# A change to a kernel

A Trainium2 kernel in raw Bass. Each change is traced through the code before it is run; then its result is given, and at the end why.

## The inputs

From the reference program:

~~~python
kernel_name = 'mk_xattn_ffn_d2_seqx_r8_51dac0'
~~~

The reference program's inputs, by name, type and shape:

~~~text
x: float32 [128, 64, 128]
ctx_1024: float32 [128, 64, 128]
L0_xattn_Wq: float32 [128, 128]
L0_xattn_bq: float32 [128]
L0_xattn_Wk: float32 [128, 128]
L0_xattn_bk: float32 [128]
L0_xattn_Wv: float32 [128, 128]
L0_xattn_bv: float32 [128]
L0_xattn_Wo: float32 [128, 128]
L0_xattn_bo: float32 [128]
L0_xattn_Wg: float32 [128, 1]
L0_xattn_ln_q_g: float32 [128]
L0_xattn_ln_q_b: float32 [128]
L0_xattn_ln_kv_g: float32 [128]
L0_xattn_ln_kv_b: float32 [128]
L0_xattn_ln_o_g: float32 [128]
L0_xattn_ln_o_b: float32 [128]
L0_ffn_w1_w: float32 [512, 128]
L0_ffn_w1_s: float32 [512]
L0_ffn_w2_w: float32 [512, 128]
L0_ffn_w2_s: float32 [512]
L0_ffn_h1_w: float32 [512, 512]
L0_ffn_h1_s: float32 [512]
L0_ffn_h2_w: float32 [512, 512]
L0_ffn_h2_s: float32 [512]
L0_ffn_w3_w: float32 [128, 512]
L0_ffn_w3_s: float32 [128]
L1_xattn_w_q: float32 [128, 128]
L1_xattn_b_q: float32 [128]
L1_xattn_w_k: float32 [128, 128]
L1_xattn_b_k: float32 [128]
L1_xattn_w_v: float32 [128, 128]
L1_xattn_b_v: float32 [128]
L1_xattn_w_o: float32 [128, 128]
L1_xattn_b_o: float32 [128]
L1_ffn_W1: float32 [128, 512]
L1_ffn_b1: float32 [512]
L1_ffn_W2: float32 [512, 128]
L1_ffn_b2: float32 [128]
~~~

## The kernel

This version passes the check below. Parts that the changes do not touch are left out, as marked.

~~~python
from contextlib import ExitStack
import concourse.bass as bass
from concourse import mybir
ALU = mybir.AluOpType
ACT = mybir.ActivationFunctionType
AX = mybir.AxisListType
F32 = mybir.dt.float32
F32R = mybir.dt.float32r
BF16 = mybir.dt.bfloat16
I32 = mybir.dt.int32
P = 128
EPS = 1e-5
HEADS = 16
HEAD_DIM = 8
SEQ = 64
PER_TILE = P // SEQ
PAIRS = HEADS // 2
PAIR_COLS = 32
UNROLL = 4
UNIT_TILES = 2
UNIT = UNIT_TILES * P
GROUPS = 4
SETS = HEADS // GROUPS
PARTS = 3
def wait(eng, sem, count):
    if isinstance(count, int) and count <= 0:
        return
    eng.wait_ge(sem, count)
def span(i, width):
    return slice(i * width, (i + 1) * width) if isinstance(i, int) else bass.ds(i * width, width)
class Steps:
    def __init__(self, total, lead, lag, unroll):
        self.total, self.first, self.last, self.unroll = total, -lead, total + lag, unroll
# ... lines 34 to 43 left out
    def on(self, i):
        return not isinstance(i, int) or 0 <= i < self.total
CHUNK_TILES = 4
CHUNK = CHUNK_TILES * P
class Front:
    def __init__(self, nc, ctx, name, slots):
        def sb(part, shape, dt=F32):
            return ctx.enter_context(nc.sbuf_tensor(f"{name}_{part}", shape, dt))
        def sem(part):
            return ctx.enter_context(nc.semaphore(f"{name}_{part}"))
        self.slots = slots
        self.stats = sb("stats", [P, slots, CHUNK_TILES, 6])
        self.moments = sb("moments", [P, slots, CHUNK_TILES, 2])
        self.spread = sb("spread", [P, slots, CHUNK_TILES])
        self.rstd = sb("rstd", [P, slots, CHUNK_TILES])
        self.normed = sb("normed", [P, slots, CHUNK_TILES, P])
        self.x_hi, self.x_lo = sb("x_hi", [P, slots, CHUNK], F32R), sb("x_lo", [P, slots, CHUNK], F32R)
        self.stats_chain = sem("stats_chain")
        self.spread_ready = sem("spread_ready")
        self.rstd_ready = sem("rstd_ready")
        self.norm_ready = sem("norm_ready")
        self.in_t_done = sem("in_t_done")
# ... lines 66 to 74 stand in the diff
def front_moments(nc, t, front, dve, i, s):
    for k in range(CHUNK_TILES):
        last = nc.vector.bn_aggr(front.moments[:, s, k, :], front.stats[:, s, k, :])
    last.then_inc(front.stats_chain, 1)
def front_spread(nc, t, front, dve, i, s):
    dve.wait_ge(front.stats_chain, 2 * i + 2)
    wait(dve, front.rstd_ready, i + 1 - front.slots)
    nc.vector.tensor_scalar(front.spread[:, s, :], front.moments[:, s, :, 1], EPS, None, ALU.add).then_inc(front.spread_ready, 1)
def front_power(nc, t, front, pool, i, s):
    pool.wait_ge(front.spread_ready, i + 1)
# ... lines 85 to 95 stand in the diff
    pe.wait_ge(front.norm_ready, i + 1)
    wait(pe, front.x_lo_ready, i)
    for k in range(CHUNK_TILES):
        last = nc.tensor.transpose(bank[:, k * P:(k + 1) * P], front.normed[:, s, k, :], t.ident[:, :])
    last.then_inc(front.in_t_done, 1)
def front_take_in(nc, t, front, act, i, s, bank):
    act.wait_ge(front.in_t_done, i + 1)
    wait(act, front.up_done, 4 * (i + 1 - front.slots))
    nc.scalar.activation(front.x_hi[:, s, :], bank, ACT.Copy).then_inc(front.x_hi_ready, 1)
def front_split_in(nc, t, front, dve, i, s, bank):
    dve.wait_ge(front.x_hi_ready, i + 1)
    nc.vector.tensor_tensor(front.x_lo[:, s, :], bank, front.x_hi[:, s, :].bitcast(F32), ALU.subtract).then_inc(front.x_lo_ready, 1)
COLS = {name: n for n, name in enumerate(("bq", "bk", "bv", "ln_q_g", "ln_q_b", "ln_kv_g", "ln_kv_b", "b_q", "b_k", "b_v", "Wg"))}
FF_GROUPS, FF0_GROUPS = 13, 11
FF_FIRST = 3
FF_RAW_TILE = 12
# ... lines 112 to 119 stand in the diff
        def sem(part):
            return ctx.enter_context(nc.semaphore(f"open_{part}"))
        self.wide = scratch[:, 0:3, :]
        self.ps = ps
        self.piece_row = ctx.enter_context(nc.sbuf_tensor("piece_row", [P, PER_TILE], F32))
        self.sums = ctx.enter_context(nc.sbuf_tensor("open_sums", [P, 2], F32))
# ... lines 126 to 138 left out
    first, last = (t.load_steps + [t.tiles])[n:n + 2]
    eng.dma_start(t.x[:, first * P:last * P], t.x_in[:, first * P:last * P]).then_inc(t.tiles_loaded[n], 16)
def open_scalar(nc, t, a, op, act):
    act.dma_start(t.cols[:, :], a["cols"]).then_inc(op.cols_loaded, 16)
# ... lines 143 to 156 left out
def split_weights_hi(nc, t, op, act, j):
    for g in SPLIT_STEPS.get(j, ()):
        act.wait_ge(op.ff_loaded[0 if g < FF_FIRST else 1], 16)
        nc.scalar.activation(t.w_hi[:, g, :], raw_weights(t, g), ACT.Copy).then_inc(op.hi_taken, 1)
def split_weights_lo(nc, t, op, dve, j):
    for g in SPLIT_STEPS.get(j, ()):
        dve.wait_ge(op.hi_taken, g + 1)
        nc.vector.tensor_tensor(t.w_lo[:, g, :], raw_weights(t, g), t.w_hi[:, g, :].bitcast(F32), ALU.subtract).then_inc(op.lo_taken, 1)
def open_gpsimd(nc, t, op, pool):
    nc.gpsimd.memset(t.ident[:, :], 0.0).then_inc(op.zeros_ready, 1)
# ... lines 167 to 177 left out
        last = engine.memset(t.v_by_head[b * SEQ:(b + 1) * SEQ, slots, :, c0:c0 + 1], 1.0)
# ... lines 179 to 183 left out
def open_tensor(nc, t, op, pe):
# ... lines 185 to 190 left out
    nc.tensor.matmul(op.ps[:, 3:4], op.wide[:, 2, :], t.cols[:, c["Wg"]:c["Wg"] + 1], start=True, stop=True).then_inc(op.bias_done, 1)
# ... lines 192 to 200 left out
        last = nc.tensor.matmul(op.ps[:, span(n, P)], op.wide[:, n, :], t.wa[:, n, 3, :], start=True, stop=True)
# ... lines 202 to 208 left out
        last = nc.vector.tensor_reduce(out=t.later[:, n:n + 1], in_=row_of[:, :, n + 1:, :], op=ALU.add, axis=AX.XYZ)
# ... lines 210 to 215 left out
def open_weights(nc, t, op, dve):
# ... lines 217 to 224 left out
    nc.vector.tensor_scalar(t.gate_nb[:, :], op.ps[:, 3:4], -1.0, None, ALU.mult).then_inc(op.chain, 1)
# ... lines 226 to 237 left out
def open_rows(nc, t, op, dve):
# ... lines 239 to 242 left out
    for n in range(2):
        nc.vector.tensor_tensor(t.rows[:, n, :], t.rows[:, n, :], op.ps[:, span(n, P)], ALU.add)
def attention(nc, t, a, layer, front):
    gated = layer == 0
    T = t.tiles
    N = T // UNIT_TILES
    wq, wk, wv, wo = (t.wa[:, layer, n, :] for n in range(4))
    NORMS = 2 if gated else 1
# ... lines 251 to 256 stand in the diff
        return min(count, N)
    def landed(i, slots, copies):
        return 16 * copies * (i // slots + 1)
    with ExitStack() as ctx:
        def sb(name, shape, dt=F32):
            return ctx.enter_context(nc.sbuf_tensor(f"{name}{layer}", shape, dt))
        def psum(name, n=1):
            return ctx.enter_context(nc.psum_tensor(f"{name}{layer}", [P, 512 * n], F32))
        def sem(name):
            return ctx.enter_context(nc.semaphore(f"{name}{layer}"))
        stats = sb("stats", [P, UNROLL, NORMS, UNIT_TILES, 6])
        moments = sb("moments", [P, UNROLL, NORMS, UNIT_TILES, 2])
        spread = sb("spread", [P, UNROLL, NORMS, UNIT_TILES])
        rstd = sb("rstd", [P, UNROLL, NORMS, UNIT_TILES])
        normed = sb("normed", [P, 2, NORMS, UNIT_TILES, P])
        turned = sb("turned", [P, TURNED, NORMS, UNIT])
# ... lines 273 to 279 left out
        prob_t = sb("prob_t", [P, 2, GROUPS, UNIT_TILES, SETS, SEQ])
        av = sb("av", [P, GROUPS, P])
        rden = sb("rden", [P, HEADS, PER_TILE])
        heads_out = sb("heads_out", [P, PER_TILE, P])
        out_t = sb("out_t", [P, UNIT])
        ctx_in = sb("ctx_in", [P, CTX, UNIT_TILES, P])
        if gated:
# ... lines 287 to 289 left out
            y_stats = sb("y_stats", [P, 2, UNIT_TILES, 6])
            y_moments = sb("y_moments", [P, UNROLL, UNIT_TILES, 2])
            y_spread = sb("y_spread", [P, 2, UNIT_TILES])
            y_scale = sb("y_scale", [P, UNROLL, UNIT_TILES])
            y_gain = sb("y_gain", [P, 2, UNIT_TILES, P])
        ps_w = psum("ps_w", GROUPS)
        ps_av = psum("ps_av")
        ps_mid = psum("ps_mid")
        ps_turn = psum("ps_turn")
        ps_y = psum("ps_y")
        ctx_landed = [sem(f"ctx_landed{s}_") for s in range(CTX)]
        stats_chain = sem("stats_chain")
        moments_ready = sem("moments_ready")
        pool_chain = sem("pool_chain")
        rstd_ready = sem("rstd_ready")
        normed_ready = sem("normed_ready")
        in_t_done = sem("in_t_done")
# ... lines 307 to 318 left out
        exp_done = sem("exp_done")
# ... lines 320 to 329 left out
        if gated:
# ... lines 331 to 340 left out
            lo_largest = sem("lo_largest")
            lo_row_ready = sem("lo_row_ready")
# ... lines 343 to 347 left out
        with nc.Block() as block:
            @block.tensor
            def _(pe):
                def half_step(turned_unit, turned_half, unit, half):
                    i = turned_unit
                    if on(i):
                        wait(pe, shift_landed[i % 2], landed(i, 2, PER_TILE))
                        wait(pe, top_ready, 2 * min(i + 2, N - 1) + turned_half + 1)
                        wait(pe, exp_done, 2 * (i - 1) + turned_half + 1)
# ... lines 357 to 361 left out
                    if on(unit):
# ... lines 363 to 365 left out
                        wait(pe, exp_done, 2 * (unit - 3) + half + 1)
                    for k in range(UNIT_TILES):
                        for b in range(PER_TILE):
                            at = slice((PER_TILE * k + b) * SEQ, (PER_TILE * k + b + 1) * SEQ)
                            for g in range(GROUPS):
                                rows = slice(32 * g, 32 * (g + 1))
                                out = ps_w[b * SEQ:(b + 1) * SEQ, g * 512 + k * 256:g * 512 + (k + 1) * 256]
                                if g // 2 == half and on(unit):
                                    score = nc.tensor.matmul(out, qk_t[rows, unit % QKT, 0, at], qk_sets[rows, unit % UNROLL, :, 1, at],
                                                             start=True, stop=True)
                                if g // 2 == turned_half and on(i):
                                    shifted = nc.tensor.matmul(out, qk_t[rows, i % QKT, 1, at], qk_sets[rows, i % UNROLL, :, 0, at],
                                                               start=False, stop=k == UNIT_TILES - 1)
                    if on(i):
                        shifted.then_inc(shifted_done, 1)
# ... lines 381 to 388 stand in the diff
                        for n in range(NORMS):
                            for k in range(UNIT_TILES):
# ... lines 391 to 396 stand in the diff
                    half_step(j - 2, 0, j, 1)
                    lead(j, 0)
                    i = j - 3
                    if on(i):
                        wait(pe, exp_done, 2 * (i + 1))
# ... lines 402 to 404 left out
                        for k in range(UNIT_TILES):
                            for g in range(GROUPS):
# ... lines 407 to 420 left out
                    if on(i):
# ... lines 422 to 430 left out
                        nc.tensor.matmul(ps_mid[:, UNIT:2 * UNIT], wk, from_ctx, start=True, stop=True).then_inc(qk_done, 1)
# ... lines 432 to 438 left out
                    if on(i):
# ... lines 440 to 442 left out
                        nc.tensor.transpose(ps_turn[:, 0:P], top_parts[:, i % 2, :, :, :].rearrange("p g c m -> p (g c m)"),
                                            t.ident[:, :]).then_inc(top_turned, 1)
# ... lines 445 to 460 left out
                    if on(i):
# ... lines 462 to 464 left out
                        if gated:
                            for k in range(UNIT_TILES):
                                last = nc.tensor.matmul(ps_mid[:, UNIT + k:UNIT + k + 1], turned[:, i % TURNED, 0, k * P:(k + 1) * P],
                                                        t.gate_col[:, :], start=True, stop=True)
                            last.then_inc(gate_done, 1)
                        for k in range(UNIT_TILES):
                            last = nc.tensor.matmul(ps_mid[:, k * P:(k + 1) * P], from_ctx[:, k * P:(k + 1) * P], wv, start=True, stop=True)
# ... lines 472 to 474 left out
                    if j == N + 2:
                        wait(pe, exp_done, 2 * N)
                        front_turn_in(nc, t, front, pe, 0, 0, ps_w[:, 0:CHUNK])
                if gated:
# ... lines 479 to 490 stand in the diff
                    wait(act, shifted_done, 2 * i + half + 1)
                    wait(act, pv_done, i - 1)
                    nc.scalar.activation(prob_t[:, i % 2, 2 * half:2 * half + 2, :, :, :].rearrange("p g k m q -> p (g k m q)"),
# ... lines 494 to 505 stand in the diff
                        exps(j - 2, 0)
                    i = j - 3
# ... lines 508 to 512 left out
                    if on(i):
                        act.wait_ge(heads_t_done, i + 1)
                        wait(act, y_done, i)
                        nc.scalar.activation(out_t[:, :].rearrange("p (k b q) -> p b k q", k=UNIT_TILES, b=PER_TILE),
                                             ps_turn[:, 0:UNIT].rearrange("p (b k q) -> p b k q", k=UNIT_TILES, b=PER_TILE),
# ... lines 518 to 536 left out
                    if on(i):
                        act.wait_ge(top_turned, i + 1)
                        nc.scalar.activation(rounded[:, 0, :], ps_turn[:, 0:P], ACT.Copy, scale=-1.0).then_inc(top_split, 1)
# ... lines 540 to 573 left out
                    if gated and j in LO_STEPS:
                        if j == N - 4:
                            act.wait_ge(normed_ready, N)
# ... lines 577 to 581 left out
                    if j == N + 2:
                        front_take_in(nc, t, front, act, 0, 0, ps_w[:, 0:CHUNK])
# ... lines 584 to 587 left out
                for j in range(-5, N + 5):
                    step(j)
            @block.gpsimd
            def _(pool):
                def step(j):
# ... lines 593 to 602 stand in the diff
                                last = nc.gpsimd.tensor_scalar(normed[:, i % 2, n, k, :], src, moments[:, s, n, k, 0:1],
# ... lines 604 to 626 stand in the diff
                    if gated and on(i):
                        pool.wait_ge(y_spread_ready, i + 1)
# ... lines 629 to 638 left out
                        nc.gpsimd.tensor_tensor(t.x[:, span(i, UNIT)], y_gain[:, i % 2, :, :].rearrange("p k d -> p (k d)"),
                                                t.x[:, span(i, UNIT)], ALU.add).then_inc(x_done, 1)
                    if j == N:
# ... lines 642 to 649 left out
            def _(dve):
                def highest(i, half):
                    wait(dve, scores_done, 2 * i + half + 1)
                    wait(dve, top_turned, i - 1)
                    nc.vector.tensor_reduce(out=top[:, i % 2, half, :], in_=bank_pair(half).rearrange("p (a q) -> p a q", q=SEQ),
                                            op=ALU.max, axis=AX.X).then_inc(top_ready, 1)
                def step(j):
# ... lines 657 to 659 left out
                    if gated and on(i):
                        dve.wait_ge(y_chain, 2 * i + 1)
                        for k in range(UNIT_TILES):
# ... lines 663 to 675 stand in the diff
                                last = nc.vector.bn_stats(stats[:, s, n, k, :], src)
                        last.then_inc(stats_chain, 1)
                    i = j - 5
                    if gated and on(i):
# ... lines 680 to 682 left out
                        nc.vector.scalar_tensor_tensor(out=y_spread[:, i % 2, :], in0=gate_sq[:, span(i, UNIT_TILES)], scalar=EPS,
                                                       in1=y_moments[:, i % UNROLL, :, 1], op0=ALU.mult, op1=ALU.add).then_inc(y_spread_ready, 1)
                        wait(dve, x_done, i - 1)
                        for k in range(UNIT_TILES):
                            last = nc.vector.scalar_tensor_tensor(out=y_gain[:, i % 2, k, :], in0=y[:, i % UNROLL, k, :],
                                                                  scalar=y_moments[:, i % UNROLL, k, 0:1],
# ... lines 689 to 697 stand in the diff
                        last.then_inc(moments_ready, 1)
                    if on(j + 1):
                        highest(j + 1, 0)
                    i = j
                    if on(i):
                        dve.wait_ge(top_split, 5 * i + 2)
                        nc.vector.scalar_tensor_tensor(out=rest[:, :], in0=rounded[:, 0, :], scalar=t.later[:, 0:1],
                                                       in1=ps_turn[:, 0:P], op0=ALU.mult, op1=ALU.add).then_inc(top_split, 1)
# ... lines 706 to 711 left out
                    if on(i):
# ... lines 713 to 718 left out
                        else:
                            dve.wait_ge(biased, i + 1)
                            nc.vector.tensor_tensor(t.x[:, span(i, UNIT)], ps_y[:, 0:UNIT], t.x[:, span(i, UNIT)], ALU.add).then_inc(y_taken, 1)
# ... lines 722 to 736 left out
                    if gated and on(i):
                        dve.wait_ge(y_taken, i + 1)
                        wait(dve, y_chain, 2 * i)
                        for k in range(UNIT_TILES):
                            last = nc.vector.bn_stats(y_stats[:, i % 2, k, :], y[:, i % UNROLL, k, :])
                        last.then_inc(y_chain, 1)
                    if j == N:
                        wait(dve, x_done if gated else y_taken, 2)
                        front_measure(nc, t, front, dve, 0, 0)
                        front_moments(nc, t, front, dve, 0, 0)
                        front_spread(nc, t, front, dve, 0, 0)
                    if j == N + 1:
                        front_normalise(nc, t, front, dve, 0, 0)
# ... lines 750 to 764 stand in the diff
                                last = nc.vector.tensor_scalar(normed[:, i % 2, n, k, :], src, moments[:, i % UNROLL, n, k, 0:1],
                                                               rstd[:, i % UNROLL, n, k:k + 1], ALU.subtract, ALU.mult)
                        last.then_inc(normed_ready, 1)
                    if gated:
                        if j == 0:
                            dve.wait_ge(op.zeros_ready, op.LATE_ZEROS)
                            value_ones(nc.vector, t, slice(FIRST_SLOTS, UNROLL)).then_inc(op.chain, 1)
# ... lines 772 to 777 left out
                for j in range(-5, N + 5):
# ... lines 779 to 784 left out
            def _(sp):
                def load_ctx(i):
# ... lines 787 to 789 left out
                    if gated:
                        wait(sp, normed_ready, i + 1 - CTX)
                        sp.dma_start(ctx_in[:, s, :, :].rearrange("p k d -> p (k d)"), t.ctx_in[:, span(i, UNIT)]).then_inc(ctx_landed[s], 16)
                    else:
                        wait(sp, v_done, i + 1 - CTX)
                        wait(sp, qk_done, i + 1 - CTX)
                        sp.dma_start(ctx_in[:, s, :, :].rearrange("p k d -> p (k d)"),
                                     t.ctx_t[:, span(i, UNIT)]).then_inc(ctx_landed[s], 16)
# ... lines 798 to 820 left out
                for j in range(-8, N + 5):
                    step(j)
def split_products(nc, out, w_hi, w_lo, x_hi, x_lo, first, last):
    if w_lo is not None:
        nc.tensor.matmul(out, w_lo, x_hi, start=first, stop=False)
    nc.tensor.matmul(out, w_hi, x_lo, start=first and w_lo is None, stop=False)
    return nc.tensor.matmul(out, w_hi, x_hi, start=False, stop=last)
def gated_feed_forward(nc, t, front):
    N = t.tiles // CHUNK_TILES
    steps = Steps(N, lead=2, lag=2, unroll=1)
# ... lines 831 to 836 stand in the diff
            return ctx.enter_context(nc.sbuf_tensor(f"g_{name}", shape, dt))
        def psum(name, n=1):
            return ctx.enter_context(nc.psum_tensor(f"g_{name}", [P, 512 * n], F32))
        def sem(name):
            return ctx.enter_context(nc.semaphore(f"g_{name}"))
        h = sb("h", [P, 2, CHUNK])
        silu = sb("silu", [P, 2, CHUNK])
        h_hi = [sb(f"h_hi{n}", [P, 4, CHUNK], F32R) for n in range(LEVELS)]
        h_lo = [sb(f"h_lo{n}", [P, 4, CHUNK], F32R) for n in range(LEVELS)]
        out_t = sb("out_t", [P, CHUNK])
        ps = psum("ps", 6)
        ps_in = psum("ps_in")
        ps_out = psum("ps_out")
        done = [front.up_done, sem("done1"), sem("done2")]
        silu_ready = sem("silu_ready")
        act_ready = [sem(f"act_ready{n}") for n in range(LEVELS)]
        hi_ready = [sem(f"hi_ready{n}") for n in range(LEVELS)]
        lo_ready = [sem(f"lo_ready{n}") for n in range(LEVELS)]
        out_done = sem("out_done")
        out_taken = sem("out_taken")
        back_done = sem("back_done")
        x_done = sem("x_done")
        def bank(n):
            return ps[:, n * 512:(n + 1) * 512]
        def pair(o):
            return (4, 0, 2, 4)[o]
        with nc.Block() as block:
            @block.tensor
            def _(pe):
                def program(with_lo):
                    def w(g, cols):
                        return t.w_hi[:, g, cols], t.w_lo[:, g, cols] if with_lo else None
                    def up(i, outputs):
                        if not on(i):
                            return
                        pe.wait_ge(front.x_lo_ready, i + 1)
                        for o in outputs:
                            wait(pe, *((act_ready[0], 4 * i), (act_ready[1], 4 * i - 2),
                                       (act_ready[1], 4 * i), (act_ready[0], 4 * i + 1))[o])
                            for g in range(2):
                                last = split_products(nc, bank(pair(o) + g), *w(g, slice(o * P, (o + 1) * P)),
# ... lines 878 to 898 left out
                    def down(i):
                        if not on(i):
                            return
                        final = isinstance(i, int) and i + 1 >= N
# ... lines 903 to 905 left out
                        for c in range(4):
                            if final:
                                wait(pe, lo_ready[LEVELS - 1], 4 * i + c + 1)
                            last = split_products(nc, ps_out[:, :], *w(10, slice(c * P, (c + 1) * P)),
                                                  h_hi[LEVELS - 1][:, c, :], h_lo[LEVELS - 1][:, c, :], c == 0, c == 3)
                        last.then_inc(out_done, 1)
                    def turn_back(i):
                        if on(i):
                            pe.wait_ge(out_taken, i + 1)
                            for k in range(CHUNK_TILES):
# ... lines 916 to 922 stand in the diff
                        down(j - 1)
                        up(j + 1, (2, 3))
# ... lines 925 to 934 stand in the diff
                    if not on(i):
                        return
                    for o in range(4):
                        wait(act, done[level], 4 * i + o + 1)
                        wait(act, lo_ready[level], 4 * i + o - 1)
                        if o < 2:
                            if level == 1:
                                wait(act, lo_ready[2], 4 * i)
                            elif isinstance(i, int) and i + 1 >= N:
# ... lines 944 to 976 left out
                def step(j, u):
                    if ahead(j + 1):
                        front_take_in(nc, t, front, act, j + 1, 0, ps_in[:, :])
                    hidden(j, 1)
                    silu_stage(j + 1, after=j - 1)
                    hidden(j, 2)
                steps.run(act, step)
# ... lines 984 to 990 stand in the diff
            def _(dve):
                def split_lo(i, level, o):
# ... lines 993 to 1006 left out
                def residual(i):
                    if on(i):
                        dve.wait_ge(back_done, i + 1)
                        nc.vector.tensor_tensor(t.x[:, span(i, CHUNK)], ps_out[:, :], t.x[:, span(i, CHUNK)], ALU.add).then_inc(x_done, 1)
                def step(j, u):
                    if ahead(j + 1):
# ... lines 1013 to 1021 stand in the diff
                        for o in range(1, 4):
                            split_lo(j, 1, o)
                    product_stage(j + 1)
# ... lines 1025 to 1030 stand in the diff
                steps.run(dve, step)
def plain_feed_forward(nc, t, front):
    N = t.tiles // CHUNK_TILES
    steps = Steps(N, lead=3, lag=3, unroll=2)
    on = steps.on
    def ahead(i):
        return on(i) and not (isinstance(i, int) and i == 0)
    with ExitStack() as ctx:
        def sb(name, shape, dt=F32):
            return ctx.enter_context(nc.sbuf_tensor(f"p_{name}", shape, dt))
        def psum(name, n=1):
            return ctx.enter_context(nc.psum_tensor(f"p_{name}", [P, 512 * n], F32))
        def sem(name):
            return ctx.enter_context(nc.semaphore(f"p_{name}"))
        h = sb("h", [P, 4, CHUNK])
        h_hi, h_lo = sb("h_hi", [P, 2, 4, CHUNK], F32R), sb("h_lo", [P, 2, 4, CHUNK], F32R)
        out_t = sb("out_t", [P, 2, CHUNK])
        ps = psum("ps", 4)
        ps_in = psum("ps_in")
        ps_out = psum("ps_out", 2)
        ps_back = psum("ps_back")
        up_done = front.up_done
        h_ready = sem("h_ready")
        hi_ready = sem("hi_ready")
        lo_ready = sem("lo_ready")
# ... lines 1056 to 1061 left out
            return of[:, n * 512:(n + 1) * 512]
        with nc.Block() as block:
# ... lines 1064 to 1070 stand in the diff
                            wait(pe, h_ready, 4 * (j - 1) + o + 1)
                            last = split_products(nc, bank(ps, o), t.w_hi[:, FF0_GROUPS, cols], t.w_lo[:, FF0_GROUPS, cols],
                                                  front.x_hi[:, u, :], front.x_lo[:, u, :], True, True)
                            last.then_inc(up_done, 1)
                    if ahead(j + 1):
                        front_turn_in(nc, t, front, pe, j + 1, 1 - u, ps_in)
                    i, s = j - 1, 1 - u
                    if on(i):
                        wait(pe, lo_ready, 4 * i + 4)
                        wait(pe, out_taken, i - 1)
                        for c in range(4):
                            cols = slice(c * P, (c + 1) * P)
                            last = split_products(nc, bank(ps_out, s), t.w_hi[:, FF0_GROUPS + 1, cols], t.w_lo[:, FF0_GROUPS + 1, cols],
# ... lines 1084 to 1094 left out
            def _(act):
                def step(j, u):
# ... lines 1097 to 1103 left out
                    for o in range(5):
                        if on(j) and o < 4:
                            wait(act, up_done, 4 * j + o + 1)
                            wait(act, lo_ready, 4 * j + o - 3)
                            nc.scalar.activation(h[:, o, :], bank(ps, o), ACT.Relu, bias=t.b1[:, o:o + 1]).then_inc(h_ready, 1)
# ... lines 1109 to 1121 left out
            def _(dve):
# ... lines 1123 to 1126 left out
                def step(j, u):
                    i, s = j - 3, 1 - u
                    if on(i):
                        dve.wait_ge(back_done, i + 1)
                        nc.vector.tensor_tensor(t.x[:, span(i, CHUNK)], ps_back[:, :], t.x[:, span(i, CHUNK)], ALU.add).then_inc(x_done, 1)
# ... lines 1132 to 1152 left out
            def _(sp):
# ... lines 1154 to 1156 left out
                sp.wait_ge(stored, 16 * N)
class Tensors:
    pass
def two_layer_xattn_ffn(nc, a, out):
    with ExitStack() as ctx:
        def sb(name, shape, dt=F32):
            return ctx.enter_context(nc.sbuf_tensor(name, shape, dt))
# ... lines 1164 to 1169 left out
        t.ctx_in = a["ctx"]
        t.ident = sb("ident", [P, P])
# ... lines 1172 to 1177 left out
        t.qk_sets = sb("qk_sets", [P, UNROLL, SETS, 2, UNIT])
        t.shift = sb("shift", [P, 2, GROUPS * P], BF16)
        t.v_by_head = sb("v_by_head", [P, UNROLL, UNIT_TILES * HEADS, PAIR_COLS])
        t.wa = sb("wa", [P, 2, 4, P])
        t.qk_bias = sb("qk_bias", [P, 2, 2])
        t.rows = sb("rows", [P, 4, P])
        t.bias_row, t.ln_o_g, t.ln_o_b = t.rows[:, 0:2, :], t.rows[:, 2, :], t.rows[:, 3, :]
        t.gate_col = sb("gate_col", [P, 1])
        t.gate_nb = sb("gate_nb", [P, 1])
        t.w_hi = sb("w_hi", [P, FF_GROUPS, 512], F32R)
# ... lines 1188 to 1193 stand in the diff
        t.cols = sb("cols", [P, a["cols"].shape[1]])
        n = len(COLS)
        t.s = t.cols[:, n:n + 16].rearrange("p (n o) -> p n o", o=4)
        t.s3, t.b1, t.b2 = t.cols[:, n + 16:n + 17], t.cols[:, n + 17:n + 21], t.cols[:, n + 21:n + 22]
# ... lines 1198 to 1248 left out
~~~

## The check

Each version is built for the chip and then run in the instruction-level simulator with its race detector on. The run must end, and the outputs must be finite and agree with the reference within bounds. A version can fail by a data race, a semaphore race, a deadlock, NaN or inf, wrong values, a read of memory that it has not written, or a refusal by the build. The simulator fills memory that was never written with NaN and refuses most reads of bytes that still belong to an earlier tile.

## Change 1, to the kernel above

~~~diff
--- before.py
+++ after.py
@@ -66,9 +66,10 @@
         self.x_hi_ready = sem("x_hi_ready")
         self.x_lo_ready = sem("x_lo_ready")
         self.up_done = sem("up_done")
-def front_measure(nc, t, front, dve, i, s):
+def front_measure(nc, t, front, dve, i, s, chunk=None):
+    chunk = i if chunk is None else chunk
     for k in range(CHUNK_TILES):
-        last = nc.vector.bn_stats(front.stats[:, s, k, :], t.x[:, span(i * CHUNK_TILES + k, P)])
+        last = nc.vector.bn_stats(front.stats[:, s, k, :], t.x[:, span(chunk * CHUNK_TILES + k, P)])
     last.then_inc(front.stats_chain, 1)
     dve.wait_ge(front.stats_chain, 2 * i + 1)
     wait(dve, front.norm_ready, i + 1 - front.slots)
@@ -85,11 +86,12 @@
     wait(pool, front.norm_ready, i + 1 - front.slots)
     nc.gpsimd.tensor_tensor(front.rstd[:, s, :], front.spread[:, s, :], t.minus_half[:, 0:CHUNK_TILES],
                             ALU.pow).then_inc(front.rstd_ready, 1)
-def front_normalise(nc, t, front, dve, i, s):
+def front_normalise(nc, t, front, dve, i, s, chunk=None):
+    chunk = i if chunk is None else chunk
     dve.wait_ge(front.rstd_ready, i + 1)
     wait(dve, front.in_t_done, i + 1 - front.slots)
     for k in range(CHUNK_TILES):
-        last = nc.vector.tensor_scalar(front.normed[:, s, k, :], t.x[:, span(i * CHUNK_TILES + k, P)],
+        last = nc.vector.tensor_scalar(front.normed[:, s, k, :], t.x[:, span(chunk * CHUNK_TILES + k, P)],
                                        front.moments[:, s, k, 0:1], front.rstd[:, s, k:k + 1], ALU.subtract, ALU.mult)
     last.then_inc(front.norm_ready, 1)
 def front_turn_in(nc, t, front, pe, i, s, bank):
@@ -112,8 +114,8 @@
 SPLIT_STEPS = {-2: range(0, 7), **{j: range(j + 4, j + 5) for j in range(3, 9)}}
 LATE_GROUPS = 7
 EARLY_UNITS = 3
-FILL = ({(-3, 0): 5, (-1, 1): 6, (1, 0): 2, (1, 1): 6},
-        {(-3, 0): 12, (-2, 0): 2, (-1, 1): 8, (0, 0): 2, (1, 0): 2, (1, 1): 6})
+FILL = ({(-3, 0): 4, (-2, 0): 2, (-1, 0): 2, (-1, 1): 13, (0, 1): 8, (1, 0): 2, (1, 1): 6},
+        {(-3, 0): 4, (-2, 0): 2, (-1, 0): 2, (-1, 1): 8, (0, 0): 2, (1, 0): 2, (1, 1): 6})
 FIRST_SLOTS = 2
 class Opening:
     def __init__(self, nc, ctx, scratch, ps):
@@ -251,6 +253,7 @@
     SEQS = UNIT_TILES * PER_TILE
     LO_STEPS = {N - 4: (0,), N - 3: (1,), N - 2: (2,), N - 1: (3,), N: (4, 5), N + 1: (6, 7)}
     TURNED, CTX, QKT = 3, 5, 5
+    READY = 0 if gated else 2
     def on(i):
         return 0 <= i < N
     def upto(count):
@@ -381,8 +384,8 @@
                     if on(unit):
                         score.then_inc(scores_done, 1)
                 def turn_in(i, j):
-                    if on(i):
-                        pe.wait_ge(normed_ready, i + 1)
+                    if on(i) and i >= READY:
+                        pe.wait_ge(normed_ready, i + 1 - READY)
                         wait(pe, turned_taken, i)
                         wait(pe, out_t_ready, j - 3)
                         wait(pe, top_split, 5 * upto(j + 1) - 2)
@@ -391,6 +394,14 @@
                                 last = nc.tensor.transpose(ps_turn[:, (2 * n + k) * P:(2 * n + k + 1) * P],
                                                            normed[:, i % 2, n, k, :], t.ident[:, :])
                         last.then_inc(in_t_done, 1)
+                def first_products(outputs):
+                    pe.wait_ge(front.x_lo_ready, 1)
+                    pe.wait_ge(exp_done, 2 * N)
+                    for o in outputs:
+                        cols = slice(o * P, (o + 1) * P)
+                        last = split_products(nc, ps_w[:, o * 512:(o + 1) * 512], t.w_hi[:, FF0_GROUPS, cols], t.w_lo[:, FF0_GROUPS, cols],
+                                              front.x_hi[:, 0, :], front.x_lo[:, 0, :], True, True)
+                        last.then_inc(front.up_done, 1)
                 def lead(j, place):
                     keep_streaming(nc, t, ps_av[:, :], FILL[layer].get((j, place), 0))
                 def step(j):
@@ -479,12 +490,14 @@
                     open_tensor(nc, t, op, pe)
                 for j in range(-5, N + 5):
                     step(j)
+                    if not gated and j >= N + 3:
+                        first_products((0, 1) if j == N + 3 else (2, 3))
                     if gated and j == N + 3:
-                        pe.wait_ge(lo_largest, 1)
-                        nc.tensor.transpose(ps_mid[0:1, 0:P], t.lo_max[:, :], t.ident[:, :]).then_inc(lo_row_ready, 1)
+                        pe.wait_ge(lo_largest, 2)
+                        nc.tensor.transpose(ps_mid[0:1, 0:P], t.lo_none[:, :], t.ident[:, :]).then_inc(lo_row_ready, 1)
                 if gated:
-                    pe.wait_ge(lo_largest, 2)
-                    t.lo_bits = pe.value_load(t.lo_bits_row[0:1, 0:1].bitcast(I32))
+                    pe.wait_ge(lo_largest, 3)
+                    t.lows_absent = pe.value_load(t.lo_bits_row[0:1, 0:1].bitcast(I32))
             @block.scalar
             def _(act):
                 def exps(i, half):
@@ -494,12 +507,14 @@
                                          bank_pair(half), ACT.Exp).then_inc(exp_done, 1)
                 def take_turned(i):
                     if on(i):
-                        act.wait_ge(in_t_done, i + 1)
+                        if i >= READY:
+                            act.wait_ge(in_t_done, i + 1 - READY)
+                        at = 0 if i >= READY else i * UNIT
                         wait(act, qk_done, i + 1 - TURNED)
                         wait(act, v_done, i + 1 - TURNED)
                         if gated:
                             wait(act, gate_done, i + 1 - TURNED)
-                        nc.scalar.activation(turned[:, i % TURNED, :, :].rearrange("p n k -> p (n k)"), ps_turn[:, 0:NORMS * UNIT],
+                        nc.scalar.activation(turned[:, i % TURNED, :, :].rearrange("p n k -> p (n k)"), ps_turn[:, at:at + NORMS * UNIT],
                                              ACT.Copy).then_inc(turned_taken, 1)
                 def step(j):
                     if on(j - 2):
@@ -593,10 +608,10 @@
                     i = j + 4
                     if on(i) and i >= EARLY_UNITS:
                         s = i % UNROLL
-                        pool.wait_ge(rstd_ready, i + 1)
+                        pool.wait_ge(rstd_ready, i + 1 - READY)
                         if i == EARLY_UNITS:
-                            pool.wait_ge(normed_ready, EARLY_UNITS)
-                        wait(pool, in_t_done, i - 1)
+                            pool.wait_ge(normed_ready, EARLY_UNITS - READY)
+                        wait(pool, in_t_done, i - 1 - READY)
                         for n in range(NORMS):
                             for k in range(UNIT_TILES):
                                 src = ctx_in[:, i % CTX, k, :] if n else t.x[:, span(i * UNIT_TILES + k, P)]
@@ -604,23 +619,23 @@
                                                                rstd[:, s, n, k:k + 1], ALU.subtract, ALU.mult)
                         last.then_inc(normed_ready, 1)
                     i = j + 5
-                    if on(i):
+                    if on(i) and i >= READY:
                         s = i % UNROLL
-                        pool.wait_ge(moments_ready, i + 1)
-                        wait(pool, normed_ready, i - 3)
+                        pool.wait_ge(moments_ready, i + 1 - READY)
+                        wait(pool, normed_ready, i - 3 - READY)
                         if gated:
                             nc.gpsimd.tensor_scalar(spread[:, s, 0, :], moments[:, s, 0, :, 1], 1.0 + EPS, EPS * EPS, ALU.mult, ALU.add)
                             nc.gpsimd.tensor_scalar(spread[:, s, 1, :], moments[:, s, 1, :, 1], 1.0, EPS, ALU.mult, ALU.add).then_inc(pool_chain, 1)
                         else:
                             nc.gpsimd.tensor_scalar(spread[:, s, 0, :], moments[:, s, 0, :, 1], 1.0, EPS, ALU.mult, ALU.add).then_inc(pool_chain, 1)
-                        pool.wait_ge(pool_chain, i + 1)
+                        pool.wait_ge(pool_chain, i + 1 - READY)
                         nc.gpsimd.tensor_tensor(rstd[:, s, :, :], spread[:, s, :, :],
                                                 t.minus_half[:, 0:NORMS * UNIT_TILES].rearrange("p (n k) -> p n k", n=NORMS),
                                                 ALU.pow).then_inc(rstd_ready, 1)
                     if gated and j == 0:
                         pool.wait_ge(op.l1_loaded, 32)
                     if on(j):
-                        wait(pool, normed_ready, j + 1)
+                        wait(pool, normed_ready, j + 1 - READY)
                         rows = t.x[:, span(j, UNIT)].rearrange("p (k d) -> p k d", d=P)
                         nc.gpsimd.tensor_tensor(rows, rows, closing_row.unsqueeze(1).to_broadcast([P, UNIT_TILES, P]), ALU.add).then_inc(biased, 1)
                     i = j - 5
@@ -663,13 +678,13 @@
                             last = nc.vector.bn_aggr(y_moments[:, i % UNROLL, k, :], y_stats[:, i % 2, k, :])
                         last.then_inc(y_chain, 1)
                     i = j + 5
-                    if on(i):
+                    if on(i) and i >= READY:
                         s = i % UNROLL
                         if gated:
                             wait(dve, ctx_landed[i % CTX], landed(i, CTX, 1))
                             if i * UNIT_TILES in t.load_steps:
                                 wait(dve, t.tiles_loaded[t.load_steps.index(i * UNIT_TILES)], 16)
-                        wait(dve, normed_ready, i - 3)
+                        wait(dve, normed_ready, i - 3 - READY)
                         for n in range(NORMS):
                             for k in range(UNIT_TILES):
                                 src = ctx_in[:, i % CTX, k, :] if n else t.x[:, span(i * UNIT_TILES + k, P)]
@@ -689,9 +704,9 @@
                                                                   in1=t.ln_o_g[:, :], op0=ALU.subtract, op1=ALU.mult)
                         last.then_inc(y_gain_ready, 1)
                     i = j + 5
-                    if on(i):
+                    if on(i) and i >= READY:
                         s = i % UNROLL
-                        dve.wait_ge(stats_chain, i + 1)
+                        dve.wait_ge(stats_chain, i + 1 - READY)
                         for n in range(NORMS):
                             for k in range(UNIT_TILES):
                                 last = nc.vector.bn_aggr(moments[:, s, n, k, :], stats[:, s, n, k, :])
@@ -750,15 +765,17 @@
                     if gated and j == N + 2:
                         dve.wait_ge(lo_summed, 8)
                         nc.vector.tensor_reduce(out=t.lo_max[:, :], in_=t.lo_sum[:, :], op=ALU.max, axis=AX.X).then_inc(lo_largest, 1)
+                        dve.wait_ge(lo_largest, 1)
+                        nc.vector.tensor_scalar(t.lo_none[:, :], t.lo_max[:, :], 0.0, None, ALU.is_equal).then_inc(lo_largest, 1)
                     if gated and j == N + 3:
                         dve.wait_ge(lo_row_ready, 1)
-                        nc.vector.tensor_reduce(out=t.lo_bits_row[:, :], in_=ps_mid[0:1, 0:P], op=ALU.max, axis=AX.X).then_inc(lo_largest, 1)
+                        nc.vector.tensor_reduce(out=t.lo_bits_row[:, :], in_=ps_mid[0:1, 0:P], op=ALU.min, axis=AX.X).then_inc(lo_largest, 1)
                     if j == N + 2:
                         front_split_in(nc, t, front, dve, 0, 0, ps_w[:, 0:CHUNK])
                     i = j + 4
-                    if on(i) and i < EARLY_UNITS:
-                        dve.wait_ge(rstd_ready, i + 1)
-                        wait(dve, in_t_done, i - 1)
+                    if READY <= i < EARLY_UNITS:
+                        dve.wait_ge(rstd_ready, i + 1 - READY)
+                        wait(dve, in_t_done, i - 1 - READY)
                         for n in range(NORMS):
                             for k in range(UNIT_TILES):
                                 src = ctx_in[:, i % CTX, k, :] if n else t.x[:, span(i * UNIT_TILES + k, P)]
@@ -831,6 +848,8 @@
     on = steps.on
     def ahead(i):
         return on(i) and not (isinstance(i, int) and i == 0)
+    def following(i):
+        return isinstance(i, int) and i == N
     LEVELS = 3
     with ExitStack() as ctx:
         def sb(name, shape, dt=F32):
@@ -916,7 +935,7 @@
                                 last = nc.tensor.transpose(ps_out[:, k * P:(k + 1) * P], out_t[:, k * P:(k + 1) * P], t.ident[:, :])
                             last.then_inc(back_done, 1)
                     def step(j, u):
-                        if ahead(j + 1):
+                        if ahead(j + 1) or following(j + 1):
                             front_turn_in(nc, t, front, pe, j + 1, 0, ps_in)
                         middle(j, 1)
                         up(j + 1, (0, 1))
@@ -925,10 +944,10 @@
                         turn_back(j - 1)
                         middle(j, 2)
                     steps.run(pe, step)
-                with pe.If(t.lo_bits):
+                with pe.If(t.lows_absent):
+                    program(with_lo=False)
+                with pe.Else():
                     program(with_lo=True)
-                with pe.Else():
-                    program(with_lo=False)
             @block.scalar
             def _(act):
                 def hidden(i, level):
@@ -984,7 +1003,7 @@
             @block.gpsimd
             def _(pool):
                 def step(j, u):
-                    if ahead(j + 2):
+                    if ahead(j + 2) or following(j + 2):
                         front_power(nc, t, front, pool, j + 2, 0)
                 steps.run(pool, step)
             @block.vector
@@ -1013,9 +1032,11 @@
                         front_split_in(nc, t, front, dve, j + 1, 0, ps_in[:, :])
                     if ahead(j + 2):
                         front_measure(nc, t, front, dve, j + 2, 0)
+                    if following(j + 2):
+                        front_measure(nc, t, front, dve, N, 0, chunk=0)
                     if on(j):
                         split_lo(j, 1, 0)
-                    if ahead(j + 2):
+                    if ahead(j + 2) or following(j + 2):
                         front_moments(nc, t, front, dve, j + 2, 0)
                         front_spread(nc, t, front, dve, j + 2, 0)
                     if on(j):
@@ -1025,6 +1046,8 @@
                     residual(j - 1)
                     if ahead(j + 2):
                         front_normalise(nc, t, front, dve, j + 2, 0)
+                    if following(j + 2):
+                        front_normalise(nc, t, front, dve, N, 0, chunk=0)
                     if on(j):
                         for o in range(4):
                             split_lo(j, 2, o)
@@ -1064,7 +1087,7 @@
             @block.tensor
             def _(pe):
                 def step(j, u):
-                    if on(j):
+                    if ahead(j):
                         wait(pe, front.x_lo_ready, j + 1)
                         for o in range(4):
                             cols = slice(o * P, (o + 1) * P)
@@ -1188,6 +1211,7 @@
         t.w_lo = sb("w_lo", [P, FF_GROUPS, 512], F32R)
         t.lo_sum = sb("lo_sum", [P, 8])
         t.lo_max = sb("lo_max", [P, 1])
+        t.lo_none = sb("lo_none", [P, 1])
         t.lo_bits_row = sb("lo_bits", [1, 1])
         t.load_steps = [0, 4, FF_RAW_TILE, FF_RAW_TILE + 4 * LATE_GROUPS]
         t.tiles_loaded = [ctx.enter_context(nc.semaphore(f"tiles_loaded{n}")) for n in range(len(t.load_steps))]
~~~

### Trace

1. Hunks in order.
- `front_measure` and `front_normalise` take `chunk`, which moves only the `t.x` read.
- `FILL` changes counts and places of streaming into `ps_av`.
- `READY = 0 if gated else 2` shifts the counts of `normed_ready`, `in_t_done`, `rstd_ready`, `moments_ready`, `pool_chain` and `stats_chain`, and skips units 0 and 1 in layer 1.
- `first_products` writes four banks of `ps_w` and increments `front.up_done`.
- The lo flag goes through a new `t.lo_none`; the `If` arms swap.
- `take_turned` reads `ps_turn[:, at:...]`.
- The gated feed-forward gains `following(i)` in PE, Pool and DVE.
- The plain one skips its products for j=0.

2. Does `following` fire? It needs an int j: N-2 on DVE and Pool, N-1 on PE. `Steps.run` is left out. However, `on` returns True for any symbolic index, so a symbolic step must have all its stages live, and with `front_measure(j + 2)` that means j+2 < N. Thus j=N-2 and j=N-1 must be ints already. It fires once per engine.

3. Counts of the front at i=N, slots=1. `front_measure` increments `stats_chain` to 2N+1 and waits `2 * i + 1`; moments take it to 2N+2, which `front_spread` waits for. Pool waits `spread_ready` N+1 and gives `rstd_ready` N+1. DVE then waits that and `in_t_done` N, given by the transposes of chunk N-1 in PE step N-2. `norm_ready` becomes N+1. PE step N-1 waits `norm_ready` N+1 and `x_lo_ready` N, given by the split of chunk N-1 at DVE step N-2. Earlier chunks form the same chain, with no cycle back to PE step N-1.

4. Is chunk 0 of `t.x` final at DVE step N-2? `residual(j - 1)` handles chunk 0 at j=1, after that step's measure. `t.load_steps` ends at 12+28=40 tiles, so there are more than 40 tiles and N is at least 11; the measure comes at step 9 or later. Is it ordered on DVE itself? The Trainium skill's Vector page warns that DRAIN does not make a same-engine read after write safe. Between them lie steps with `dve.wait_ge(front.stats_chain, ...)`, raised by DVE instructions issued after the residual on its strict FIFO. Those waits separate the two by many finished instructions.

5. What is left in PSUM? Gated: `ps` 6 banks (0-5), `ps_in` bank 6, `ps_out` bank 7. Attention: `ps_w` 0-3, `ps_av` 4, `ps_mid` 5, `ps_turn` 6, `ps_y` 7. Each stack fills all eight banks, so no other tensor can shift it when allocation follows the printed order. So `ps_turn1` is the old `ps_in`. Act's `front_take_in` keeps `ahead(j + 1)` alone, so nothing overwrites or drains chunk N's transposes. Columns: `k * P` for k=0..3, so tiles 0,1 at 0..255 and 2,3 at 256..511. `at = i * UNIT` gives 0 and 256 with width `NORMS * UNIT` = 256. Shapes agree, and `turned` holds 256 columns in a slot.

6. Does the value match? The old layer-1 path computes variance*1.0+EPS and pow with `t.minus_half`; the front adds EPS and uses the same power, with the same subtract and mult. The bias add to `t.x` at Pool step j in layer 1 comes after, since the front ran in the previous block. The code leans on a block's end for order between blocks, as it does for all its reused banks; the lines printed do not show that barrier.

7. Could PE overwrite bank 6 before Act takes unit 1? `turn_in(2, j)` does `wait(pe, turned_taken, i)` = 2, so both units are taken. The other writer is the top transpose of unit 0 at PE step 0. DVE prepares unit j+4, and `upto(j + 1)` puts a turn-in beside the top work of unit j, so unit 2 is turned before step 0 unless its call, which is left out, lags oddly. The top transpose also depends on scores of unit 0.

8. Layer-1 counts by hand. Unit 2: stats at j=-3, `stats_chain` 1, wait 2+1-2=1; `moments_ready` 1; `pool_chain` 1; `rstd_ready` 1. DVE normalises at i=2 with `rstd_ready` 1, giving `normed_ready` 1. Pool unit 3 waits `rstd_ready` 2 and `normed_ready` 3-2=1, so the two incrementing engines are ordered. Its slot is 3%2=1, never used before in this layer, and `in_t_done` 3-1-2=0 is right. Unit 4 writes slot 0, waiting `in_t_done` 1, which is unit 2's. Stats slot reuse at i=6 waits `normed_ready` 1, unit 2. Last unit N-1: `normed_ready` N-2, `in_t_done` N-2, both reached. The bias of unit 2 waits `normed_ready` 1. All agree.

9. `first_products` at PE steps N+3, N+4. Bank 0 was last read by `front_split_in`, whose completion is `x_lo_ready` 1; Act's take came before that. Banks 1-3 are free at `exp_done` 2N, and each exp follows its `highest` through the shifted products that wait `top_ready`. Group 11 lies within 13. Operands have the F32R types and slot 0 that plain used at j=0. `up_done` reaches 4. In plain, `if ahead(j)` skips int 0 only; products of j=1 wait `h_ready` 1..4, and Relu waits `up_done` 1..4, already met. Plain's `ps` is banks 0-3, again the same addresses, output o in bank o.

10. The lo flag. DVE: max gives `lo_largest` 1, waited for before `is_equal` reads it; that gives 2. PE waits 2, transposes [128,1] to `ps_mid[0:1, 0:P]`; DVE's min gives 3; PE waits 3 and loads. All-zero lows give 1.0, whose bits are nonzero, so `program(with_lo=False)` runs; any nonzero low gives 0 and the Else arm. Sense preserved, and `t.lo_none` is written before it is read.

11. `FILL`. New places at j=-2..0 write `ps_av`, whose first real use is unit 0 at j=3. (-3,0) and (1,1) streamed there before and after them already, so no reader of that bank is newly caught between. `keep_streaming` is left out. The new SBUF tensor is 4 bytes a partition; the total cannot be formed.

12. No fault stands. The riskiest new access is Act's `ps_turn[:, at:at + NORMS * UNIT]` for units 0 and 1, data left by another tensor. It is closed by the equal bank 6, by `following` on PE, and by `wait(pe, turned_taken, i)`. What remains open is the barrier between blocks and the unseen lines. The forecast is a pass.

Verdict before the run: it passes the check (chance of passing: 80 in 100).

### Result

The version read memory that it had not written, or went out of bounds.

~~~text
RuntimeError: Attempt to read data for psum tensor ps_turn1 (id: 12) accessed memory that's potentially conflicting with
  - g_ps_in (line 858, 
~~~

## Why change 1 failed

Another version passed the same check. Against the failing version:

~~~diff
--- before.py
+++ after.py
@@ -295,10 +295,10 @@
             y_spread = sb("y_spread", [P, 2, UNIT_TILES])
             y_scale = sb("y_scale", [P, UNROLL, UNIT_TILES])
             y_gain = sb("y_gain", [P, 2, UNIT_TILES, P])
-        ps_w = psum("ps_w", GROUPS)
+        ps_w = t.ps_w
         ps_av = psum("ps_av")
         ps_mid = psum("ps_mid")
-        ps_turn = psum("ps_turn")
+        ps_turn = t.ps_turn
         ps_y = psum("ps_y")
         ctx_landed = [sem(f"ctx_landed{s}_") for s in range(CTX)]
         stats_chain = sem("stats_chain")
@@ -863,8 +863,8 @@
         h_hi = [sb(f"h_hi{n}", [P, 4, CHUNK], F32R) for n in range(LEVELS)]
         h_lo = [sb(f"h_lo{n}", [P, 4, CHUNK], F32R) for n in range(LEVELS)]
         out_t = sb("out_t", [P, CHUNK])
-        ps = psum("ps", 6)
-        ps_in = psum("ps_in")
+        ps_more = psum("ps_more", 2)
+        ps_in = t.ps_turn
         ps_out = psum("ps_out")
         done = [front.up_done, sem("done1"), sem("done2")]
         silu_ready = sem("silu_ready")
@@ -876,7 +876,7 @@
         back_done = sem("back_done")
         x_done = sem("x_done")
         def bank(n):
-            return ps[:, n * 512:(n + 1) * 512]
+            return t.ps_w[:, n * 512:(n + 1) * 512] if n < GROUPS else ps_more[:, (n - GROUPS) * 512:(n - GROUPS + 1) * 512]
         def pair(o):
             return (4, 0, 2, 4)[o]
         with nc.Block() as block:
@@ -1068,8 +1068,8 @@
         h = sb("h", [P, 4, CHUNK])
         h_hi, h_lo = sb("h_hi", [P, 2, 4, CHUNK], F32R), sb("h_lo", [P, 2, 4, CHUNK], F32R)
         out_t = sb("out_t", [P, 2, CHUNK])
-        ps = psum("ps", 4)
-        ps_in = psum("ps_in")
+        ps = t.ps_w
+        ps_in = t.ps_turn
         ps_out = psum("ps_out", 2)
         ps_back = psum("ps_back")
         up_done = front.up_done
@@ -1203,6 +1203,8 @@
         t.v_by_head = sb("v_by_head", [P, UNROLL, UNIT_TILES * HEADS, PAIR_COLS])
         t.wa = sb("wa", [P, 2, 4, P])
         t.qk_bias = sb("qk_bias", [P, 2, 2])
+        t.ps_w = ctx.enter_context(nc.psum_tensor("ps_w", [P, 512 * GROUPS], F32))
+        t.ps_turn = ctx.enter_context(nc.psum_tensor("ps_turn", [P, 512], F32))
         t.rows = sb("rows", [P, 4, P])
         t.bias_row, t.ln_o_g, t.ln_o_b = t.rows[:, 0:2, :], t.rows[:, 2, :], t.rows[:, 3, :]
         t.gate_col = sb("gate_col", [P, 1])
~~~

In the gated feed-forward, `following(j + 1)` makes PE transpose chunk 0 into `ps_in`, the tensor `g_ps_in`. In layer 1, `READY` is 2, so `turn_in` skips units 0 and 1. `take_turned` then reads `ps_turn[:, at:at + NORMS * UNIT]` at columns 0 and 256, with no earlier write under the name `ps_turn1`. The message names that read and `g_ps_in`. The deciding rule is stated with the check: most reads of bytes that still belong to an earlier tensor are refused.

The repair allocates `t.ps_turn` once and uses it as `ps_turn` and `ps_in`, so writer and reader share one tensor. It computes nothing new. It silences the ownership check, and it also replaces a reliance on equal placement with a declared one.

The plain phase has the same form: `first_products` writes `ps_w`, while Relu reads plain's own `ps` for j=0. The repair shares `t.ps_w` there. A refusal there in the failing version is likely, but not run.

On a chip the bytes are probably right. In printed order both tensors fall in bank 6, and the PSUM page says nothing resets its data within a process. Placement by that order is inferred and the chip was not run, so only the checker objecting is likely. In the passing kernel, each unit's `turn_in` wrote `ps_turn` before `take_turned` waited on `in_t_done`.

The trace in hindsight. Step 5 went wrong. It had the exact pair, "So `ps_turn1` is the old `ps_in`", and closed on equal bank and columns. It assumed that equal addresses suffice, without testing the check's stated refusal of bytes belonging to an earlier tensor. The two separate `psum(...)` calls, `ps_in = psum("ps_in")` and `ps_turn = psum("ps_turn")`, showed two owners before the run.

Step 9 repeated the error for plain's `ps`: "again the same addresses". Step 12 even called the read "data left by another tensor", yet closed it by the bank, the writer and `turned_taken`; none of these gives `ps_turn1` a first write.

The counts in steps 3 and 8 recount correctly: `stats_chain` 2N+2 in the front, and `normed_ready` N-2 in layer 1. The bank totals of eight also hold. Step 7 was incomplete: its "The other writer is the top transpose" leaves out the heads' transposes, which Act's read of `ps_turn[:, 0:UNIT]` after `heads_t_done` implies. They follow unit 0's exps, so the omission did not cause this failure.

To carry over. When a change hands PSUM data from one phase to the next, check that writer and reader use the same tensor object. Matching banks and columns of two separately allocated tensors does not satisfy a checker that tracks ownership.
